# A change to a kernel

A Trainium2 kernel in raw Bass. Each change is traced through the code before it is run; then its result is given, and at the end why.

## The inputs

From the reference program:

~~~python
kernel_name = 'mk_flamingo_gated_d1_seqx_r8_5c7a4e'
~~~

The reference program's inputs, by name, type and shape:

~~~text
x: float32 [4, 256, 256]
ctx_512: float32 [4, 256, 64]
g_xattn: float32 [1]
g_ffn: float32 [1]
L0_xattn_Wq: float32 [64, 64]
L0_xattn_Wk: float32 [64, 64]
L0_xattn_gamma_raw: float32 []
L0_ffn_gate_w: float32 [8, 256]
L0_ffn_w_gate: float32 [8, 256, 176]
L0_ffn_w_up: float32 [8, 256, 176]
L0_ffn_w_down: float32 [8, 176, 256]
L0_ffn_sw_gate: float32 [256, 704]
L0_ffn_sw_up: float32 [256, 704]
L0_ffn_sw_down: float32 [704, 256]
L0_ffn_shared_gate_w: float32 [256, 1]
~~~

## The kernel

This version passes the check below.

~~~python
from contextlib import ExitStack
import concourse.bass as bass
from concourse import mybir
ALU = mybir.AluOpType
ACT = mybir.ActivationFunctionType
F32 = mybir.dt.float32
F32R = mybir.dt.float32r
U32 = mybir.dt.uint32
P = 128
NB, NTOK, D, DC = 4, 256, 256, 64
KD = D // P
E, EI, SI = 8, 176, 704
MOE_CH = E * EI // P
CHUNKS = (E * EI + SI) // P
SH_CH = CHUNKS - MOE_CH
TAIL = E * EI + SI - CHUNKS * P
PAIRS = CHUNKS // 2
SLOTS = PAIRS + 1
TOPK = int(NTOK * 0.3)
ROUNDS = (TOPK + 7) // 8
EPS = 1e-5
CW = 10
TOPK_DONE = [1, 2, 4, 6, 8, ROUNDS]
C_SLOT = SH_CH // 2
C_SLOTS = PAIRS - C_SLOT
BIG = 3.0e38
assert 2 * PAIRS == CHUNKS and TAIL == 64 and NTOK == 2 * P
PIECE = 1024
PIECES = []
for _q in range(CHUNKS // 4):
    PIECES += [("gu", 4 * _q), ("gu", 4 * _q + 2), ("wd", 4 * _q)]
PIECES += [("tail", CHUNKS)]
C_IOTA, C_HALF, C_SCAL, C_GW = P, P + 8, P + 9, P + 12
CONST = C_GW + KD * CW
WCOLS = PIECE * (len(PIECES) - 1) + 512
RING = 5
EARLY = 7
WARM_LOAD, WARM_COPY, WARM_TOPK, WARM_Y = 7, 3, 7, 12
def gu_at(chunk):
    n = PIECES.index(("tail", CHUNKS) if chunk == CHUNKS else ("gu", chunk - chunk % 2))
    return n, n * PIECE + (0 if chunk == CHUNKS else 512 * (chunk % 2))
def wd_at(chunk):
    n = PIECES.index(("tail", CHUNKS) if chunk == CHUNKS else ("wd", chunk - chunk % 4))
    return n, n * PIECE + (256 if chunk == CHUNKS else 256 * (chunk % 4))
def is_expert(chunk):
    return SH_CH <= chunk < CHUNKS
def build(nc, x, qk_in, const, wpack, out):
    x_v = x.rearrange("b (r p) d -> p (b r) d", p=P)
    out_v = out.rearrange("b (r p) d -> p (b r) d", p=P)
    NSLOT = NB * SLOTS
    with ExitStack() as ctx:
        def sb(name, shape, dt=F32):
            return ctx.enter_context(nc.sbuf_tensor(name, shape, dt))
        def sem(name):
            return ctx.enter_context(nc.semaphore(name))
        def bank(name):
            return ctx.enter_context(nc.psum_tensor(name, [P, 512], F32))
        gate_ps = [bank("gate0"), bank("gate1")]
        up_ps = [bank("up0"), bank("up1")]
        sim_ps = bank("sim_ps")
        down_ps = [bank("down0"), bank("down1")]
        misc_ps = bank("misc")
        c_ps = sim_ps
        xs = sb("xs", [P, 2 * NB, D])
        qk_sb = sb("qk_sb", [DC, 2 * DC + NB * NTOK])
        w_qk = qk_sb[:, 0:2 * DC]
        ctxT = qk_sb[:, 2 * DC:]
        qT = sb("qT", [DC, NB * NTOK])
        kT = sb("kT", [DC, NB * NTOK])
        const_sb = sb("const_sb", [P, CONST])
        ident = const_sb[:, 0:P]
        iota8 = const_sb[:, C_IOTA:C_IOTA + 8]
        minus_half = const_sb[:, C_HALF:C_HALF + 1]
        scal_sb = const_sb[:, C_SCAL:C_SCAL + 3]
        gw_raw = const_sb[:, C_GW:C_GW + KD * CW]
        idle = sb("idle", [P, 512], mybir.dt.bfloat16)
        tscal = sb("tscal", [P, 3])
        coef = sb("coef", [P, 4])
        c_res, c_adj, c_ffn = coef[:, 1:2], coef[:, 2:3], tscal[:, 1:2]
        gw = sb("gw", [P, KD, 2 * CW], F32R)
        shared_w = sb("shared_w", [P, NB, 2])
        raw = sb("raw", [P, RING, PIECE])
        w_hi = sb("w_hi", [P, WCOLS], F32R)
        w_lo = sb("w_lo", [P, WCOLS], F32R)
        sim = sb("sim", [P, NB, 2, NTOK])
        work = sb("work", [P, 2, NTOK])
        top8 = sb("top8", [P, 2, 8])
        th1 = sb("th1", [P, 2, NTOK])
        adj = sb("adj", [P, 2, NTOK])
        st1 = sb("st1", [P, 2, 6])
        mv1 = sb("mv1", [P, NB, 2, 2])
        ln1 = sb("ln1", [P, NB, 4, 2])
        st2 = sb("st2", [P, 2, 6])
        mv2 = sb("mv2", [P, 2, 2])
        rs2 = sb("rs2", [P, 2, 2])
        y = sb("y", [P, 2, D])
        yT_hi = sb("yT_hi", [P, NB, 2 * NTOK], F32R)
        yT_lo = sb("yT_lo", [P, NB, 2 * NTOK], F32R)
        lg = sb("lg", [P, 2, CW])
        lmax = sb("lmax", [P, 2, 8])
        lidx = sb("lidx", [P, 2, 8], U32)
        lidf = sb("lidf", [P, 2, 2])
        dz = sb("dz", [P, 2, 2])
        tdz = sb("tdz", [P, 2, 2])
        wts = sb("wts", [P, 2, 3])
        pick = sb("pick", [P, 2, 2, E])
        comb = sb("comb", [P, 2, E])
        cT = sb("cT", [E, NTOK])
        c_sb = sb("c_sb", [P, 2, NTOK])
        act_in = sb("act_in", [P, 1])
        act_out = sb("act_out", [P, 1])
        silu_sb = sb("silu_sb", [P, 2, 512])
        h32 = sb("h32", [P, 2, 512])
        h_hi = sb("h_hi", [P, 3, 512], F32R)
        h_lo = sb("h_lo", [P, 3, 512], F32R)
        qk0_in, ctx_in, const_in = (sem(n) for n in ("qk0_in", "ctx_in", "const_in"))
        c_in = sem("c_in")
        x_in = [sem(f"x_in{b}") for b in range(NB)]
        raw_in = [sem(f"raw_in{s}") for s in range(RING)]
        out_sent = sem("out_sent")
        qk_ready, sim_ready, adjT_ready, yT_ready, logit_ready, cT_ready = (sem(n) for n in (
            "qk_ready", "sim_ready", "adjT_ready", "yT_ready", "logit_ready", "cT_ready"))
        gu_ready, down_done = sem("gu_ready"), sem("down_done")
        tscal_done, q_copied, sim_copied, tanh_done, th1_done, base_done = (sem(n) for n in (
            "tscal_done", "q_copied", "sim_copied", "tanh_done", "th1_done", "base_done"))
        yhi_done, tdz_done, cT_copied, silu_done, hhi_done, whi_done = (sem(n) for n in (
            "yhi_done", "tdz_done", "cT_copied", "silu_done", "hhi_done", "whi_done"))
        zeroed, xstat_step, mv1_done, topk_step, adj_done, x2a_done, x2_done = (sem(n) for n in (
            "zeroed", "xstat_step", "mv1_done", "topk_step", "adj_done", "x2a_done", "x2_done"))
        stat2_step, mv2_done, y_done, ylo_done, route_step, dz_done, comb_done = (sem(n) for n in (
            "stat2_step", "mv2_done", "y_done", "ylo_done", "route_step", "dz_done", "comb_done"))
        t2_done, hid_done, moe_added, out_done, k_copied, shared_done = (sem(n) for n in (
            "t2_done", "hid_done", "moe_added", "out_done", "k_copied", "shared_done"))
        lg_copied, tail_lo_done = sem("lg_copied"), sem("tail_lo_done")
        gw_split, coef_step, ln1_step, ln1_done = (sem(n) for n in (
            "gw_split", "coef_step", "ln1_step", "ln1_done"))
        rs2_step, rs2_done, wlo_done, hlo_done = (sem(n) for n in (
            "rs2_step", "rs2_done", "wlo_done", "hlo_done"))
        def later_sim_bank(b):
            return {1: sim_ps, 2: down_ps[0], 3: up_ps[1]}[b]
        def sim_bank(b, r):
            if b == 0:
                return (misc_ps, down_ps[1])[r][:, 0:NTOK]
            return later_sim_bank(b)[:, r * NTOK:(r + 1) * NTOK]
        def batches_of_sim(b):
            return b + 2
        def yT_bank(b, k):
            return down_ps[0][:, 0:NTOK] if b == 0 and k == 1 else misc_ps[:, k * NTOK:(k + 1) * NTOK]
        def halves_of_y(b, k):
            return 1 + k if b == 0 else b + 2
        def qk_bank(b):
            return (up_ps[1], gate_ps[0], gate_ps[1], up_ps[0])[b]
        def hidden_made(eng, s):
            if C_SLOT <= s % SLOTS < PAIRS:
                eng.wait_ge(hid_done, s // SLOTS * C_SLOTS + s % SLOTS - C_SLOT + 1)
            else:
                eng.wait_ge(t2_done, s + 1)
        def low_made(eng, s):
            if s % SLOTS == PAIRS:
                eng.wait_ge(tail_lo_done, s // SLOTS + 1)
            else:
                eng.wait_ge(hlo_done, s // SLOTS * PAIRS + s % SLOTS + 1)
        block = ctx.enter_context(nc.Block())
        @block.sync
        def _(sp):
            def spread_c(b):
                sp.wait_ge(cT_copied, b + 1)
                if b >= 2:
                    sp.wait_ge(hid_done, C_SLOTS * (b - 1))
                sp.dma_start(c_sb[:, b % 2, :], cT[:, None, :].to_broadcast([E, P // E, NTOK])).then_inc(c_in, 16)
            first = 2 * DC + NTOK
            sp.dma_start(qk_sb[:, 0:first], qk_in[:, 0:first]).then_inc(qk0_in, 16)
            sp.dma_start(xs[:, 0:2, :], x_v[:, 0:2, :]).then_inc(x_in[0], 16)
            for n in range(len(PIECES)):
                if n == len(PIECES) - 1:
                    spread_c(0)
                if n >= RING:
                    sp.wait_ge(wlo_done, n - RING + 1)
                w = min(PIECE, WCOLS - n * PIECE)
                sp.dma_start(raw[:, n % RING, 0:w], wpack[:, n * PIECE:n * PIECE + w]).then_inc(raw_in[n % RING], 16)
                if n == 0:
                    sp.dma_start(qk_sb[:, first:], qk_in[:, first:]).then_inc(ctx_in, 16)
                if 1 <= n < NB:
                    b = n
                    sp.dma_start(xs[:, 2 * b:2 * b + 2, :], x_v[:, 2 * b:2 * b + 2, :]).then_inc(x_in[b], 16)
            for b in range(NB):
                if b + 1 < NB:
                    spread_c(b + 1)
                for i in (2 * b, 2 * b + 1):
                    sp.wait_ge(out_done, i + 1)
                    sp.dma_start(out_v[:, i, :], xs[:, i, :]).then_inc(out_sent, 16)
            sp.wait_ge(out_sent, 16 * 2 * NB)
        @block.tensor
        def _(pe):
            def query_key(b, ps):
                pe.matmul(ps[:, 0:NTOK], w_qk, ctxT[:, b * NTOK:(b + 1) * NTOK],
                          start=True, stop=True).then_inc(qk_ready, 1)
            def similarity(b):
                pe.wait_ge(q_copied, b + 1)
                pe.wait_ge(k_copied, b + 1)
                for r in range(2):
                    i = 2 * b + r
                    pe.matmul(sim_bank(b, r), qT[:, i * P:(i + 1) * P], kT[:, b * NTOK:(b + 1) * NTOK],
                              start=True, stop=True).then_inc(sim_ready, 1)
            def transpose_adj(b):
                for c in range(2):
                    pe.wait_ge(adj_done, 2 * b + c + 1)
                    for r in range(2):
                        last = pe.transpose(misc_ps[:, r * NTOK + c * P:r * NTOK + (c + 1) * P],
                                            adj[:, c, r * P:(r + 1) * P], ident)
                last.then_inc(adjT_ready, 1)
            def transpose_y(b):
                for r in range(2):
                    pe.wait_ge(y_done, 2 * b + r + 1)
                    for k in range(KD):
                        half = pe.transpose(yT_bank(b, k)[:, r * P:(r + 1) * P], y[:, r, k * P:(k + 1) * P], ident)
                        if r == 1:
                            half.then_inc(yT_ready, 1)
            def logits(b):
                pe.wait_ge(yhi_done, halves_of_y(b, 1))
                pe.wait_ge(ylo_done, halves_of_y(b, 1))
                pe.wait_ge(gw_split, 2)
                for r in range(2):
                    for k in range(KD):
                        at = slice(k * NTOK + r * P, k * NTOK + (r + 1) * P)
                        base = r * 2 * CW
                        pe.matmul(misc_ps[:, base:base + 2 * CW], yT_hi[:, b, at], gw[:, k, :],
                                  start=(k == 0), stop=False, skip_group_check=True)
                        last = pe.matmul(misc_ps[:, base:base + CW], yT_lo[:, b, at], gw[:, k, 0:CW],
                                         start=False, stop=(k == KD - 1), skip_group_check=True)
                last.then_inc(logit_ready, 1)
            def transpose_comb(b):
                pe.wait_ge(comb_done, b + 1)
                for r in range(2):
                    last = pe.transpose(misc_ps[0:E, r * P:(r + 1) * P], comb[:, r, :], ident)
                last.then_inc(cT_ready, 1)
            def gate_up(s, between=None):
                g, m = s // SLOTS, s % SLOTS
                if s >= 2:
                    pe.wait_ge(silu_done, s - 1)
                    pe.wait_ge(t2_done, s - 1)
                chunks = (2 * m, 2 * m + 1) if m < PAIRS else (CHUNKS,)
                for q, c in enumerate(chunks):
                    n, col = gu_at(c)
                    if g == 0:
                        pe.wait_ge(whi_done, n + 1)
                        pe.wait_ge(wlo_done, n + 1)
                    banks = (gate_ps, up_ps) if m < PAIRS else (gate_ps,)
                    for y_part, made, parts in ((yT_hi, yhi_done, (w_hi, w_lo)), (yT_lo, ylo_done, (w_hi,))):
                        for half, dst in enumerate(banks):
                            for k in range(KD):
                                if m == 0 and q == 0 and half == 0:
                                    pe.wait_ge(made, halves_of_y(g, k))
                                wk = slice(col + (half * KD + k) * P, col + (half * KD + k + 1) * P)
                                for w in parts:
                                    last = pe.matmul(dst[s % 2][:, q * NTOK:(q + 1) * NTOK], w[:, wk],
                                                     y_part[:, g, k * NTOK:(k + 1) * NTOK],
                                                     start=(y_part is yT_hi and k == 0 and w is w_hi),
                                                     stop=(y_part is yT_lo and k == KD - 1))
                    if q == 0 and between is not None:
                        between()
                last.then_inc(gu_ready, 1)
            def down(s):
                g, m = s // SLOTS, s % SLOTS
                pe.wait_ge(hhi_done, s + 1)
                if m == 0 and g >= 1:
                    pe.wait_ge(out_done, 2 * g)
                if m == C_SLOT and g >= 1:
                    pe.wait_ge(moe_added, g)
                chunks = (2 * m, 2 * m + 1)
                if g == 0:
                    piece = wd_at(chunks[-1] if m < PAIRS else CHUNKS)[0]
                    pe.wait_ge(whi_done, piece + 1)
                    pe.wait_ge(wlo_done, piece + 1)
                if m == PAIRS:
                    col = wd_at(CHUNKS)[1]
                    for n, (rows, w) in enumerate(((slice(P - TAIL, P), w_lo), (slice(0, P), w_hi))):
                        if n == 1:
                            low_made(pe, s)
                        for r in range(2):
                            last = pe.matmul(down_ps[1][:, r * D:(r + 1) * D], h_hi[rows, s % 3, r * P:(r + 1) * P],
                                             w[rows, col:col + D], start=False, stop=(n == 1), skip_group_check=True)
                    last.then_inc(down_done, 1)
                    return
                for h, parts in ((h_hi, (w_hi, w_lo)), (h_lo, (w_hi,))):
                    if h is h_lo:
                        low_made(pe, s)
                    for q, c in enumerate(chunks):
                        wc = slice(wd_at(c)[1], wd_at(c)[1] + D)
                        for r in range(2):
                            for w in parts:
                                last = pe.matmul(down_ps[0 if is_expert(c) else 1][:, r * D:(r + 1) * D],
                                                 h[:, s % 3, q * NTOK + r * P:q * NTOK + (r + 1) * P], w[:, wc],
                                                 start=(c in (0, SH_CH) and r == 0 and h is h_hi and w is w_hi),
                                                 stop=(c == CHUNKS - 1 and h is h_lo),
                                                 skip_group_check=True)
                last.then_inc(down_done, 1)
            def keep_warm(n):
                for _ in range(n):
                    pe.matmul(gate_ps[0][:, :], idle[:, 0:P], idle[:, :], start=True, stop=True)
            pe.wait_ge(zeroed, 1)
            keep_warm(WARM_LOAD)
            pe.wait_ge(qk0_in, 16)
            query_key(0, qk_bank(0))
            keep_warm(WARM_COPY)
            similarity(0)
            pe.wait_ge(ctx_in, 16)
            for b in range(1, NB):
                query_key(b, qk_bank(b))
            for b in range(1, NB):
                similarity(b)
            pe.wait_ge(topk_step, 4 * (ROUNDS - 4))
            keep_warm(WARM_TOPK)
            pe.wait_ge(const_in, 16)
            transpose_adj(0)
            keep_warm(WARM_Y)
            pe.wait_ge(x2_done, 1)
            transpose_y(0)
            pe.wait_ge(sim_copied, batches_of_sim(NB - 1))
            for s in range(NSLOT):
                g, m = s // SLOTS, s % SLOTS
                gate_up(s, between={0: lambda: logits(g), 1: lambda: transpose_comb(g)}.get(m))
                if m == 8 and g + 1 < NB:
                    transpose_y(g + 1)
                if s >= 2:
                    down(s - 2)
                if m == 6 and g + 1 < NB:
                    pe.wait_ge(cT_copied, g + 1)
                    transpose_adj(g + 1)
            down(NSLOT - 2)
            down(NSLOT - 1)
        @block.scalar
        def _(act):
            def weights_hi(n):
                w = min(PIECE, WCOLS - n * PIECE)
                act.wait_ge(raw_in[n % RING], 16 * (n // RING + 1))
                act.activation(w_hi[:, n * PIECE:n * PIECE + w], raw[:, n % RING, 0:w], ACT.Copy).then_inc(whi_done, 1)
            def copy_q(b):
                act.wait_ge(qk_ready, b + 1)
                act.activation(qT[:, b * NTOK:(b + 1) * NTOK], qk_bank(b)[0:DC, 0:NTOK], ACT.Copy).then_inc(q_copied, 1)
            def copy_k(b):
                act.activation(kT[:, b * NTOK:(b + 1) * NTOK], qk_bank(b)[DC:2 * DC, 0:NTOK], ACT.Copy).then_inc(k_copied, 1)
            def copy_sim(b):
                if b == 0:
                    for r in range(2):
                        act.wait_ge(topk_step, 3 + r)
                        act.activation(sim[:, 0, r, :], sim_bank(0, r), ACT.Copy).then_inc(sim_copied, 1)
                else:
                    act.wait_ge(sim_ready, 2 * b + 2)
                    act.activation(sim[:, b, :, :], later_sim_bank(b)[:, :], ACT.Copy).then_inc(sim_copied, 1)
            def tanh_sim(b):
                act.wait_ge(sim_copied, batches_of_sim(b))
                if b >= 1:
                    act.wait_ge(adj_done, 2 * b)
                act.activation(th1[:, :, :], sim[:, b, :, :], ACT.Tanh, scale=1.0 / 32).then_inc(tanh_done, 1)
                act.wait_ge(tanh_done, b + 1)
                act.activation(th1[:, :, :], th1[:, :, :], ACT.Copy, bias=1.0).then_inc(th1_done, 1)
            def residual_base(b):
                act.wait_ge(ln1_done, b + 1)
                for r in range(2):
                    act.activation(xs[:, 2 * b + r, :], xs[:, 2 * b + r, :], ACT.Identity,
                                   bias=ln1[:, b, 3, r:r + 1], scale=ln1[:, b, 2, r:r + 1]).then_inc(base_done, 1)
            def split_y(b):
                if b == 0:
                    for k in range(KD):
                        act.wait_ge(yT_ready, k + 1)
                        act.activation(yT_hi[:, 0, k * NTOK:(k + 1) * NTOK], yT_bank(0, k), ACT.Copy).then_inc(yhi_done, 1)
                else:
                    act.wait_ge(yT_ready, KD * (b + 1))
                    act.activation(yT_hi[:, b, :], misc_ps[:, :], ACT.Copy).then_inc(yhi_done, 1)
            def copy_cT(b):
                act.wait_ge(cT_ready, b + 1)
                if b >= 1:
                    act.wait_ge(c_in, 16 * b)
                act.activation(cT[:, :], misc_ps[0:E, 0:NTOK], ACT.Copy).then_inc(cT_copied, 1)
            def silu(s):
                act.wait_ge(gu_ready, s + 1)
                if s >= 2:
                    act.wait_ge(t2_done, s - 1)
                if s % SLOTS < PAIRS:
                    act.activation(silu_sb[:, s % 2, :], gate_ps[s % 2][:, :], ACT.Silu).then_inc(silu_done, 1)
                else:
                    act.activation(silu_sb[P - TAIL:P, s % 2, 0:NTOK], gate_ps[s % 2][0:TAIL, 0:NTOK],
                                   ACT.Silu).then_inc(silu_done, 1)
            def hidden_hi(s):
                hidden_made(act, s)
                if s >= 3:
                    act.wait_ge(down_done, s - 2)
                rows, cols = (slice(0, P), 512) if s % SLOTS < PAIRS else (slice(P - TAIL, P), NTOK)
                act.activation(h_hi[rows, s % 3, 0:cols], h32[rows, s % 2, 0:cols], ACT.Copy).then_inc(hhi_done, 1)
            act.wait_ge(zeroed, 2)
            act.activation(act_out[:, :], act_in[:, :], ACT.Silu)
            act.wait_ge(const_in, 16)
            act.activation(tscal[:, 0:2], scal_sb[:, 0:2], ACT.Tanh).then_inc(tscal_done, 1)
            act.activation(tscal[:, 2:3], scal_sb[:, 2:3], ACT.Tanh, scale=0.5).then_inc(tscal_done, 1)
            copy_q(0)
            weights_hi(0)
            copy_sim(0)
            tanh_sim(0)
            for n in range(1, EARLY):
                weights_hi(n)
                if n == 1:
                    for b in range(1, NB):
                        copy_q(b)
                        copy_k(b)
                if n == 2:
                    residual_base(0)
                if 2 <= n <= NB:
                    copy_sim(n - 1)
            split_y(0)
            tanh_sim(1)
            for s in range(NSLOT):
                g, m = s // SLOTS, s % SLOTS
                if m == 0:
                    act.wait_ge(dz_done, g + 1)
                    act.activation(tdz[:, :, :], dz[:, :, :], ACT.Tanh, scale=0.5).then_inc(tdz_done, 1)
                if m == 1:
                    copy_cT(g)
                silu(s)
                if g == 0 and EARLY + m < len(PIECES):
                    weights_hi(EARLY + m)
                if m == 3 and g + 1 < NB:
                    residual_base(g + 1)
                if m == 8 and g + 1 < NB:
                    split_y(g + 1)
                if m == 8 and g + 1 < NB:
                    hidden_hi(s - 1)
                if m != 7 or g + 1 == NB:
                    hidden_hi(s)
                if m == 8 and g + 2 < NB:
                    tanh_sim(g + 2)
        @block.vector
        def _(dve):
            def stats(tile, st, mv, step, done, count):
                for r in range(2):
                    dve.bn_stats(st[:, r, :], tile[:, r, :]).then_inc(step, 1)
                for r in range(2):
                    dve.wait_ge(step, 2 * count + r + 1)
                    dve.bn_aggr(mv[:, r, :], st[:, r, :]).then_inc(done, 1)
            def x_stats(b):
                dve.wait_ge(x_in[b], 16)
                if b >= 1:
                    dve.wait_ge(mv1_done, 2 * b)
                stats(xs[:, 2 * b:2 * b + 2, :], st1, mv1[:, b, :, :], xstat_step, mv1_done, b)
            def topk_rounds(b, first, end):
                def follow(n):
                    if n >= 2:
                        dve.wait_ge(topk_step, n - 1)
                def source(k, r):
                    if k > 0:
                        return work[:, r, :]
                    return sim_bank(0, r) if b == 0 else sim[:, b, r, :]
                for k in range(first, end):
                    n = b * (4 * ROUNDS - 2) + 4 * k
                    for r in range(2):
                        if k == 0:
                            dve.wait_ge(*((sim_ready, r + 1) if b == 0 else (sim_copied, batches_of_sim(b))))
                        follow(n + r)
                        dve.max(top8[:, r, :], source(k, r)).then_inc(topk_step, 1)
                    if k < ROUNDS - 1:
                        for r in range(2):
                            follow(n + 2 + r)
                            dve.match_replace(work[:, r, :], top8[:, r, :], source(k, r),
                                              -BIG).then_inc(topk_step, 1)
            def adjacency(b):
                kth = TOPK - 8 * (ROUNDS - 1) - 1
                dve.wait_ge(th1_done, b + 1)
                if b >= 1:
                    dve.wait_ge(adjT_ready, b)
                for r in range(2):
                    dve.wait_ge(topk_step, (b + 1) * (4 * ROUNDS - 2) - 1 + r)
                    dve.scalar_tensor_tensor(adj[:, r, :], sim[:, b, r, :], top8[:, r, kth:kth + 1], th1[:, r, :],
                                             ALU.is_ge, ALU.mult).then_inc(adj_done, 1)
                dve.wait_ge(adj_done, 2 * (b + 1))
                dve.wait_ge(base_done, 2 * (b + 1))
                xb = xs[:, 2 * b:2 * b + 2, :]
                dve.scalar_tensor_tensor(xb, adj[:, :, :], c_adj, xb, ALU.mult, ALU.add).then_inc(x2a_done, 1)
            def finish_x2(b):
                xb = xs[:, 2 * b:2 * b + 2, :]
                dve.wait_ge(x2a_done, b + 1)
                dve.wait_ge(adjT_ready, b + 1)
                dve.scalar_tensor_tensor(xb, misc_ps[:, :].rearrange("p (r n) -> p r n", r=2), c_adj, xb,
                                         ALU.mult, ALU.add).then_inc(x2_done, 1)
                dve.wait_ge(x2_done, b + 1)
                stats(xb, st2, mv2, stat2_step, mv2_done, b)
            def normalise(b):
                dve.wait_ge(rs2_done, b + 1)
                if b >= 1:
                    dve.wait_ge(yT_ready, KD * b)
                for r in range(2):
                    dve.tensor_scalar(y[:, r, :], xs[:, 2 * b + r, :], mv2[:, r, 0:1], rs2[:, 1, r:r + 1],
                                      ALU.subtract, ALU.mult).then_inc(y_done, 1)
            def y_lo(b):
                if b == 0:
                    for k in range(KD):
                        at = slice(k * NTOK, (k + 1) * NTOK)
                        dve.wait_ge(yhi_done, halves_of_y(0, k))
                        dve.tensor_tensor(yT_lo[:, 0, at], yT_bank(0, k), yT_hi[:, 0, at].bitcast(F32),
                                          ALU.subtract).then_inc(ylo_done, 1)
                else:
                    dve.wait_ge(yhi_done, halves_of_y(b, 1))
                    dve.tensor_tensor(yT_lo[:, b, :], misc_ps[:, :], yT_hi[:, b, :].bitcast(F32),
                                      ALU.subtract).then_inc(ylo_done, 1)
            ROUTE = 11
            def route_first(b):
                n = b * ROUTE
                dve.wait_ge(logit_ready, b + 1)
                both = misc_ps[:, 0:4 * CW].rearrange("p (r h e) -> p r h e", r=2, h=2)
                dve.tensor_copy(lg[:, :, :], both[:, :, 0, :]).then_inc(lg_copied, 1)
                dve.wait_ge(lg_copied, b + 1)
                dve.tensor_tensor(lg[:, :, :], both[:, :, 1, :], lg[:, :, :], ALU.add).then_inc(route_step, 1)
                dve.wait_ge(route_step, n + 1)
                for r in range(2):
                    dve.max(lmax[:, r, :], lg[:, r, 0:E]).then_inc(route_step, 1)
                dve.wait_ge(route_step, n + 3)
                dve.tensor_tensor(dz[:, :, 1:2], lmax[:, :, 0:1], lmax[:, :, 1:2], ALU.subtract).then_inc(route_step, 1)
                dve.wait_ge(route_step, n + 4)
                dve.tensor_copy(dz[:, :, 0:1], lg[:, :, E:E + 1]).then_inc(dz_done, 1)
                for r in range(2):
                    dve.max_index(lidx[:, r, :], lmax[:, r, :], lg[:, r, 0:E]).then_inc(route_step, 1)
                dve.wait_ge(route_step, n + 6)
                dve.tensor_copy(lidf[:, :, :], lidx[:, :, 0:2]).then_inc(route_step, 1)
                dve.wait_ge(route_step, n + 7)
                dve.tensor_tensor(pick[:, :, :, :], iota8[:, None, None, :].to_broadcast([P, 2, 2, E]),
                                  lidf[:, :, :, None].to_broadcast([P, 2, 2, E]), ALU.is_equal).then_inc(route_step, 1)
            def route_second(b):
                n = b * ROUTE + 8
                dve.wait_ge(tdz_done, b + 1)
                dve.tensor_scalar(wts[:, :, 0:2], tdz[:, :, :], 0.5, 0.5, ALU.mult, ALU.add).then_inc(route_step, 1)
                dve.tensor_scalar(wts[:, :, 2:3], tdz[:, :, 1:2], -0.5, 0.5, ALU.mult, ALU.add).then_inc(route_step, 1)
                dve.wait_ge(route_step, n + 2)
                dve.tensor_tensor(pick[:, :, :, :], pick[:, :, :, :], wts[:, :, 1:3, None].to_broadcast([P, 2, 2, E]),
                                  ALU.mult).then_inc(route_step, 1)
                dve.wait_ge(route_step, n + 3)
                if b >= 1:
                    dve.wait_ge(cT_ready, b)
                dve.tensor_tensor(comb[:, :, :], pick[:, :, 0, :], pick[:, :, 1, :], ALU.add).then_inc(comb_done, 1)
                dve.tensor_scalar(shared_w[:, b, :], wts[:, :, 0], c_ffn, None, ALU.mult).then_inc(shared_done, 1)
            def hidden_up(s):
                g, m = s // SLOTS, s % SLOTS
                rows, cols, up = (slice(0, P), 512, up_ps) if m < PAIRS else (slice(P - TAIL, P), NTOK, gate_ps)
                dve.wait_ge(silu_done, s + 1)
                if s >= 2:
                    low_made(dve, s - 2)
                h = h32[rows, s % 2, 0:cols]
                dve.tensor_tensor(h, silu_sb[rows, s % 2, 0:cols], up[s % 2][rows, 0:cols], ALU.mult).then_inc(t2_done, 1)
            def hidden_c(s):
                g, m = s // SLOTS, s % SLOTS
                if not C_SLOT <= m < PAIRS:
                    return
                first = max(2 * m, SH_CH)
                dve.wait_ge(t2_done, s + 1)
                dve.wait_ge(c_in, 16 * (g + 1))
                chunks = 2 * m + 2 - first
                h = h32[:, s % 2, (first - 2 * m) * NTOK:2 * NTOK].rearrange("p (q n) -> p q n", n=NTOK)
                dve.tensor_tensor(h, h, c_sb[:, g % 2, None, :].to_broadcast([P, chunks, NTOK]),
                                  ALU.mult).then_inc(hid_done, 1)
            def tail_lo(g):
                s = g * SLOTS + PAIRS
                dve.wait_ge(hhi_done, s + 1)
                dve.wait_ge(down_done, s - 2)
                dve.tensor_tensor(h_hi[0:TAIL, s % 3, 0:NTOK], h32[P - TAIL:P, s % 2, 0:NTOK],
                                  h_hi[P - TAIL:P, s % 3, 0:NTOK].bitcast(F32), ALU.subtract).then_inc(tail_lo_done, 1)
            def add_moe(b):
                xb = xs[:, 2 * b:2 * b + 2, :]
                dve.wait_ge(down_done, SLOTS * b + PAIRS)
                dve.scalar_tensor_tensor(xb, down_ps[0][:, :].rearrange("p (r n) -> p r n", r=2), c_ffn, xb,
                                         ALU.mult, ALU.add).then_inc(moe_added, 1)
            def add_shared(b):
                dve.wait_ge(moe_added, b + 1)
                dve.wait_ge(shared_done, b + 1)
                dve.wait_ge(down_done, SLOTS * (b + 1))
                for r in range(2):
                    xr = xs[:, 2 * b + r, :]
                    dve.scalar_tensor_tensor(xr, down_ps[1][:, r * D:(r + 1) * D], shared_w[:, b, r:r + 1], xr,
                                             ALU.mult, ALU.add).then_inc(out_done, 1)
            dve.memset(idle[:, :], 0.0).then_inc(zeroed, 1)
            dve.memset(act_in[:, :], 0.0).then_inc(zeroed, 1)
            dve.wait_ge(qk_ready, 1)
            dve.tensor_copy(kT[:, 0:NTOK], qk_bank(0)[DC:2 * DC, 0:NTOK]).then_inc(k_copied, 1)
            x_stats(0)
            topk_rounds(0, 0, ROUNDS)
            adjacency(0)
            finish_x2(0)
            x_stats(1)
            normalise(0)
            y_lo(0)
            for s in range(NSLOT):
                g, m = s // SLOTS, s % SLOTS
                b = g + 1
                if m == 0:
                    if b < NB:
                        topk_rounds(b, 0, 1)
                    if g >= 1:
                        tail_lo(g - 1)
                    route_first(g)
                    route_second(g)
                if 2 < m < 5 and b < NB:
                    topk_rounds(b, *TOPK_DONE[m:m + 2])
                if m == 7 and b < NB:
                    finish_x2(b)
                    if b + 1 < NB:
                        x_stats(b + 1)
                    normalise(b)
                if m == 8 and b < NB:
                    y_lo(b)
                hidden_up(s)
                hidden_c(s)
                if m == 0 and g >= 1:
                    add_moe(g - 1)
                if m == 1 and g >= 1:
                    add_shared(g - 1)
                if m <= 2 and b < NB:
                    topk_rounds(b, *TOPK_DONE[m:m + 2])
                if m == 5 and b < NB:
                    adjacency(b)
            tail_lo(NB - 1)
            add_moe(NB - 1)
            add_shared(NB - 1)
        @block.gpsimd
        def _(pool):
            def ln1_coefficients(b):
                v = ln1[:, b, :, :]
                n = 4 * b
                pool.wait_ge(mv1_done, 2 * (b + 1))
                pool.tensor_scalar(v[:, 0, :], mv1[:, b, :, 1], EPS, None, ALU.add).then_inc(ln1_step, 1)
                pool.wait_ge(ln1_step, n + 1)
                pool.tensor_tensor(v[:, 1, :], v[:, 0, :], half_col, ALU.pow).then_inc(ln1_step, 1)
                pool.wait_ge(ln1_step, n + 2)
                pool.tensor_scalar(v[:, 1, :], v[:, 1, :], c_res, None, ALU.mult).then_inc(ln1_step, 1)
                pool.wait_ge(ln1_step, n + 3)
                pool.tensor_scalar(v[:, 2, :], v[:, 1, :], 1.0, None, ALU.add)
                pool.tensor_tensor(v[:, 3, :], v[:, 1, :], mv1[:, b, :, 0], ALU.mult).then_inc(ln1_step, 1)
                pool.wait_ge(ln1_step, n + 4)
                pool.tensor_scalar(v[:, 3, :], v[:, 3, :], -1.0, None, ALU.mult).then_inc(ln1_done, 1)
            def rstd2(b):
                pool.wait_ge(mv2_done, 2 * (b + 1))
                pool.tensor_scalar(rs2[:, 0, :], mv2[:, :, 1], EPS, None, ALU.add).then_inc(rs2_step, 1)
                pool.wait_ge(rs2_step, b + 1)
                pool.tensor_tensor(rs2[:, 1, :], rs2[:, 0, :], half_col, ALU.pow).then_inc(rs2_done, 1)
            def weights_lo(n):
                w = min(PIECE, WCOLS - n * PIECE)
                cols = slice(n * PIECE, n * PIECE + w)
                pool.wait_ge(whi_done, n + 1)
                pool.tensor_tensor(w_lo[:, cols], raw[:, n % RING, 0:w], w_hi[:, cols].bitcast(F32),
                                   ALU.subtract).then_inc(wlo_done, 1)
            def hidden_lo(s):
                pool.wait_ge(hhi_done, s + 1)
                pool.tensor_tensor(h_lo[:, s % 3, :], h32[:, s % 2, :], h_hi[:, s % 3, :].bitcast(F32),
                                   ALU.subtract).then_inc(hlo_done, 1)
            half_col = minus_half.to_broadcast([P, 2])
            pool.dma_start(const_sb[:, :], const).then_inc(const_in, 16)
            pool.wait_ge(tscal_done, 2)
            pool.tensor_scalar(coef[:, 3:4], tscal[:, 2:3], 0.125, 0.125, ALU.mult, ALU.add).then_inc(coef_step, 1)
            pool.tensor_scalar(coef[:, 0:1], tscal[:, 2:3], -0.5, 0.5, ALU.mult, ALU.add).then_inc(coef_step, 1)
            pool.wait_ge(coef_step, 2)
            pool.tensor_tensor(coef[:, 2:3], coef[:, 3:4], tscal[:, 0:1], ALU.mult).then_inc(coef_step, 1)
            pool.tensor_tensor(coef[:, 1:2], coef[:, 0:1], tscal[:, 0:1], ALU.mult).then_inc(coef_step, 1)
            pool.wait_ge(coef_step, 4)
            ln1_coefficients(0)
            gw_in = gw_raw.rearrange("p (k e) -> p k e", k=KD)
            pool.tensor_copy(gw[:, :, 0:CW], gw_in).then_inc(gw_split, 1)
            pool.wait_ge(gw_split, 1)
            pool.tensor_tensor(gw[:, :, CW:2 * CW], gw_in, gw[:, :, 0:CW].bitcast(F32), ALU.subtract).then_inc(gw_split, 1)
            for n in range(EARLY):
                weights_lo(n)
                if n == EARLY - 2:
                    rstd2(0)
            ln1_coefficients(1)
            for s in range(NSLOT):
                g, m = s // SLOTS, s % SLOTS
                if m == 7 and g + 1 < NB:
                    rstd2(g + 1)
                if m < PAIRS:
                    hidden_lo(s)
                if g == 0 and EARLY + m < len(PIECES):
                    weights_lo(EARLY + m)
                if m == 1 and g >= 1 and g + 1 < NB:
                    ln1_coefficients(g + 1)
_SHAPE = (NB, NTOK, D)
def kernel(x, ctx_512, g_xattn, g_ffn, L0_xattn_Wq, L0_xattn_Wk, L0_xattn_gamma_raw, L0_ffn_gate_w, L0_ffn_w_gate,
           L0_ffn_w_up, L0_ffn_w_down, L0_ffn_sw_gate, L0_ffn_sw_up, L0_ffn_sw_down, L0_ffn_shared_gate_w):
    import numpy as np
    import concourse.bacc as bacc
    from concourse.bass_utils import run_bass_kernel_spmd
    f = np.float32
    a = np.asarray
    def side_by_side(shared, experts):
        rows = experts.reshape(D, E, MOE_CH, P // E).transpose(0, 2, 1, 3).reshape(D, E * EI)
        return np.concatenate([shared[:, :SH_CH * P], rows, shared[:, SH_CH * P:]], axis=1)
    gate = side_by_side(a(L0_ffn_sw_gate), a(L0_ffn_w_gate).transpose(1, 0, 2))
    up = side_by_side(a(L0_ffn_sw_up), a(L0_ffn_w_up).transpose(1, 0, 2))
    down = side_by_side(a(L0_ffn_sw_down).T, a(L0_ffn_w_down).transpose(2, 0, 1)).T
    whole = CHUNKS * P
    gu = np.stack([gate[:, :whole], up[:, :whole]]).reshape(2, KD, P, CHUNKS, P).transpose(2, 3, 0, 1, 4)
    wd = down[:whole].reshape(CHUNKS, P, D).transpose(1, 0, 2)
    wpack = np.zeros((P, WCOLS), f)
    for n, (kind, c) in enumerate(PIECES):
        at = n * PIECE
        if kind == "gu":
            wpack[:, at:at + PIECE] = gu[:, c:c + 2].reshape(P, PIECE)
        elif kind == "wd":
            wpack[:, at:at + PIECE] = wd[:, c:c + 4].reshape(P, PIECE)
        else:
            both = np.concatenate([gate[:, whole:], up[:, whole:]], axis=1)
            wpack[:, at:at + 256] = both.reshape(KD, P, P).transpose(1, 0, 2).reshape(P, KD * P)
            wpack[:, at + 256:at + 512] = np.tile(down[whole:], (2, 1))
    const = np.zeros((P, CONST), f)
    const[:, 0:P] = np.eye(P, dtype=f)
    const[:, C_IOTA:C_IOTA + 8] = np.arange(8, dtype=f)
    const[:, C_HALF] = -0.5
    for n, v in enumerate((g_xattn, g_ffn, L0_xattn_gamma_raw)):
        const[:, C_SCAL + n] = a(v).reshape(-1)[0]
    gw = const[:, C_GW:].reshape(P, KD, CW)
    gw[:, :, 0:E] = a(L0_ffn_gate_w).T.reshape(KD, P, E).transpose(1, 0, 2)
    gw[:, :, E] = a(L0_ffn_shared_gate_w).reshape(KD, P).T
    const[:, C_GW:] = gw.reshape(P, KD * CW)
    arrays = {
        "x": np.ascontiguousarray(x),
        "qk_in": np.concatenate([a(L0_xattn_Wq).T, a(L0_xattn_Wk).T,
                                 a(ctx_512).transpose(2, 0, 1).reshape(DC, NB * NTOK)], axis=1),
        "const": const,
        "wpack": wpack,
    }
    nc = bacc.Bacc("TRN2", target_bir_lowering=False, num_devices=1)
    aps = [nc.dram_tensor(n, v.shape, mybir.dt.from_np(v.dtype), kind="ExternalInput").ap() for n, v in arrays.items()]
    out = nc.dram_tensor("out", _SHAPE, F32, kind="ExternalOutput").ap()
    build(nc, *aps, out)
    r = run_bass_kernel_spmd(nc, [arrays], core_ids=[0])
    return r.results[0]["out"]
~~~

## The check

Each version is built for the chip and then run in the instruction-level simulator with its race detector on. The run must end, and the outputs must be finite and agree with the reference within bounds. A version can fail by a data race, a semaphore race, a deadlock, NaN or inf, wrong values, a read of memory that it has not written, or a refusal by the build. The simulator fills memory that was never written with NaN and refuses most reads of bytes that still belong to an earlier tile.

## Change 1, to the kernel above

~~~diff
--- before.py
+++ after.py
@@ -35,6 +35,7 @@
 WCOLS = PIECE * (len(PIECES) - 1) + 512
 RING = 5
 EARLY = 7
+QUIET = 4
 WARM_LOAD, WARM_COPY, WARM_TOPK, WARM_Y = 7, 3, 7, 12
 def gu_at(chunk):
     n = PIECES.index(("tail", CHUNKS) if chunk == CHUNKS else ("gu", chunk - chunk % 2))
@@ -315,8 +316,8 @@
             transpose_adj(0)
             keep_warm(WARM_Y)
             pe.wait_ge(x2_done, 1)
+            pe.wait_ge(sim_copied, batches_of_sim(NB - 1))
             transpose_y(0)
-            pe.wait_ge(sim_copied, batches_of_sim(NB - 1))
             for s in range(NSLOT):
                 g, m = s // SLOTS, s % SLOTS
                 gate_up(s, between={0: lambda: logits(g), 1: lambda: transpose_comb(g)}.get(m))
@@ -663,9 +664,10 @@
             pool.wait_ge(gw_split, 1)
             pool.tensor_tensor(gw[:, :, CW:2 * CW], gw_in, gw[:, :, 0:CW].bitcast(F32), ALU.subtract).then_inc(gw_split, 1)
             for n in range(EARLY):
+                if n == QUIET:
+                    rstd2(0)
+                    pool.wait_ge(y_done, 2)
                 weights_lo(n)
-                if n == EARLY - 2:
-                    rstd2(0)
             ln1_coefficients(1)
             for s in range(NSLOT):
                 g, m = s // SLOTS, s % SLOTS
~~~

### Trace

1. Hunks in order.
   - Constants: adds `QUIET = 4`, used only on the Pool queue.
   - Tensor queue: `pe.wait_ge(sim_copied, batches_of_sim(NB - 1))` moves from after `transpose_y(0)` to before it. This touches `sim_copied`, `y_done`, `yT_ready` and the banks `misc_ps` and `down_ps[0]`.
   - Pool prologue: `rstd2(0)` moves from after `weights_lo(5)` to before `weights_lo(4)`, followed by a new `pool.wait_ge(y_done, 2)`. This touches `mv2`, `rs2`, `rs2_step`, `rs2_done`, `y_done` and, by delay, `wlo_done` and the `raw` ring.

2. `QUIET` is below `EARLY = 7`, so the branch is taken exactly once, at n = 4. `rstd2(0)` still runs once: `rs2_step` reaches 1 and `rs2_done` reaches 1. The counts for `rstd2(g + 1)` at m = 7 are unchanged.

3. Can the moved tensor wait hang? The target is `batches_of_sim(3)` = 5. `copy_sim(0)` gives 2 increments, and `copy_sim(n - 1)` at n = 2, 3, 4 gives 3 more. The last follows `weights_hi(4)`, which waits `raw_in[4]` >= 16. Piece 4 is loaded without a `wlo_done` wait, because `if n >= RING` starts at 5.
   - `residual_base(0)` at n = 2 needs `ln1_done` 1, which Pool gives before its weight loop.
   - `copy_sim(1..3)` need `sim_ready` 4, 6, 8. The tensor queue issued those in `similarity(b)`, ahead of the wait.
   - `split_y(0)`, which needs `yT_ready`, comes after `weights_hi(6)` and so after the fifth increment. No cycle arises there.

4. Does the new Pool wait close a cycle? `y_done` 2 needs `normalise(0)`, hence `rs2_done` 1, which Pool gives just before waiting. The Vector queue ahead of it is traced back:
   - `x_stats(1)` waits `x_in[1]`; SP sends it at n = 1, before any ring wait.
   - `finish_x2(0)` needs `adjT_ready` 1. `transpose_adj(0)` needs `adj_done` 2, which needs `th1_done` 1; `tanh_sim(0)` precedes ACT's loop.
   - `base_done` 2 comes at ACT n = 2.

   None of these needs `wlo_done` >= 5.

5. What happens to the ring while Pool is stopped with `wlo_done` = 4? SP piece 5 needs 1, piece 6 needs 2, piece 7 needs 3 and piece 8 needs 4. Piece 9 needs 5 and stalls. ACT's `weights_hi(5)` and `weights_hi(6)` need pieces 5 and 6 only. SP owes nothing else before `y_done`: `x_in[0]` is sent before the loop, the other `x_in` loads are issued at n = 1 to 3 and `ctx_in` at n = 0. Once `y_done` is 2, Pool does `weights_lo(4)` after `whi_done` 5, and piece 9 follows. The stall is finite.

6. Which orders did the old place of `rstd2(0)` carry? `rs2_done` came after `weights_lo(5)`, hence after `whi_done` 6, hence after ACT's `copy_sim(3)`. So `y_done` implied that `copy_sim(2)` had read `down_ps[0]`. That implication is now gone, since `rstd2(0)` follows only `weights_lo(3)`, i.e. `whi_done` 4, and `copy_sim(2)` comes after `weights_hi(3)`.
   - `yT_bank(0, 1)` is `down_ps[0]`, the bank that `later_sim_bank(2)` returns. Would the transpose overwrite unread similarities or collide with ACT's read? The moved wait for 5 now stands before `transpose_y(0)`. All five increments are needed, `copy_sim(2)` among them, each attached to its activation. Closed by that line.

7. The other bank, `misc_ps`: `copy_sim(0)` and the top-k reads precede `adj_done`, and `finish_x2(0)`'s read precedes `mv2_done`, `rs2_done` and `y_done`. Closed.
   `gate_up(0)` still comes after the `sim_copied` wait on the in-order tensor queue, so the protection of `up_ps[1]` and `sim_ps` remains. `gate_ps[0]` and `up_ps[0]` were freed by `q_copied` and `k_copied` before `similarity(3)`.

8. Other readers of the lost order: `topk_rounds(1, 0, 1)` waits `sim_copied` 3 itself. `gate_up` and `down` wait `whi_done` and `wlo_done` per piece. `y_lo(0)` waits `yhi_done`.

9. Data in `rstd2(0)`: `mv2` is covered by `mv2_done` 2, and the `pow` by `rs2_step` 1. The Trainium skill states that consecutive Pool instructions are no barrier between its cores; here the wait stands between them anyway. `half_col` lies in `const_sb`, ordered by `const_in` through `tscal_done`. Next, `mv2` is rewritten only in `finish_x2(1)`, after `normalise(0)` waited `rs2_done`.

10. Semaphore meaning: `y_done` rises only on the Vector queue. Value 2 is reached by `normalise(0)` alone; the third increment needs `rs2_done` 2, which Pool gives much later, in its slot loop. No other increment can meet the new wait. `ln1_coefficients(1)` needs `mv1_done` 4, already given before `normalise(0)`.

11. No fault was found. No shape, operand or arithmetic changes. The riskiest new access is `transpose_y(0)` into `down_ps[0]`, with its incidental order removed; the `sim_copied` wait now ahead of it closes it. The forecast is a pass.

Verdict before the run: it passes the check (chance of passing: 95 in 100).

### Result

The version passed the check. It also gave the right result on a Trainium2 chip.

## Why change 1 passed

A near version failed with a data race:

~~~text
PsumBankConflict: PSUM bank conflict (core 0): PE WRITE(down0) and the earlier Activation READ(down0) both use PSUM bank 5, partitions 0-31, and nothing orders them: the earlier instruction is Activation instruction #22 and engine PE is only synchronized with Activation instructions through #21.
Prior Instruction I-1717 : ACT Activation wait:S[sim_ready]>=6 out=[dt.float32@sim_set+1024:[[2048, 128], [1, 512]]] in=[dt.float32@down0_set:[[512, 128], [1, 512]], 0, 1, 0] func=ActivationFunctionType.Copy  update:S[sim_copied]++1
[cut]
~~~

From that version to this one:

~~~diff
--- before.py
+++ after.py
@@ -317,6 +317,6 @@
             keep_warm(WARM_Y)
             pe.wait_ge(x2_done, 1)
+            pe.wait_ge(sim_copied, batches_of_sim(NB - 1))
             transpose_y(0)
-            pe.wait_ge(sim_copied, batches_of_sim(NB - 1))
             for s in range(NSLOT):
                 g, m = s // SLOTS, s % SLOTS
~~~

The easiest place to break was bank `down0`. `later_sim_bank(2)` and `yT_bank(0, 1)` are both `down_ps[0]`, so `copy_sim(2)` must finish reading before `transpose_y(0)` writes.

In the starting kernel, `rstd2(0)` stood after `weights_lo(5)`. `normalise(0)` waits for `rs2_done`, so `y_done` came after `whi_done` 6, which follows `copy_sim(2)` and `copy_sim(3)` on the Activation queue. Moving `rstd2(0)` before `weights_lo(4)` leaves only `whi_done` 4, from `weights_hi(3)`, which stands just before `copy_sim(2)`.

The near version's message shows that gap. The read waits `sim_ready` >= 6, so it is `copy_sim(2)`. Counting Activation instructions from the first `Silu`, `weights_hi(3)` is 21 and `copy_sim(2)` is 22, matching "only synchronized with Activation instructions through #21". The PE write is likely the k = 1 transpose of `transpose_y(0)`.

The version run here puts `pe.wait_ge(sim_copied, batches_of_sim(NB - 1))` first. Its target 5 needs all five increments of `copy_sim`, that of `copy_sim(2)` included. The rule is the message's: an ordered wait must separate two engines on one bank and quadrant; the Trainium skill's PSUM page says the same of the chip.

The new Pool wait ends, because nothing before `y_done` 2 needs `wlo_done` 5.

The trace in hindsight. The forecast was right. Step 6 decided it: it found that the old place of `rstd2(0)` had ordered `down_ps[0]` by accident, and that the moved wait replaces that order. The near version's message confirms the lost order exactly.

The recount agrees: `sim_copied` reaches 2 + 3 = 5, piece 9 is the first load to need `wlo_done` 5, and the early Pool wait needs only `y_done` 2. The result settles the doubt of steps 3 to 5, whether either wait closes a cycle: the run ended, in the simulator and on the chip.

To carry over. When an instruction is moved earlier on one queue, list the orders that its old place gave to other engines through semaphores, and check that each PSUM bank used again still has a wait covering its last reader.
